# Bounding the number of token-dispatch scatters in flight on the GpSimd queue

A Trainium2 kernel in raw Bass, reviewed for correctness before it was run.

## The reference

~~~python
import numpy as np
import jax
import jax.numpy as jnp
def _softmax(x, axis=-1):
    return jax.nn.softmax(x, axis=axis)
def _gelu(x):
    return jax.nn.gelu(x, approximate=True)
def _silu(x):
    return jax.nn.silu(x)
def _sigmoid(x):
    return jax.nn.sigmoid(x)
def _layernorm(x, axis=-1, eps=1e-05):
    m = jnp.mean(x, axis=axis, keepdims=True)
    v = jnp.var(x, axis=axis, keepdims=True)
    return (x - m) / jnp.sqrt(v + eps)
def _scatter_add(tgt, idx, src, axis=0):
    return tgt.at[idx].add(src)
def _segment_sum(src, seg, n):
    return jax.ops.segment_sum(src, seg, n)
kernel_name = 'mk_pixart_resid_d1_seqx_r4_f05788'
def setup_inputs(seed: int=0):
    np.random.seed(seed)
    _w = jnp.asarray
    def _rec_inputs():
        import jax
        import jax.numpy as jnp
        _rk = jax.random.key(seed)
        x = -0.003379 + 0.9984 * jax.random.normal(jax.random.fold_in(_rk, 1), (2, 1024, 256), jnp.float32)
        _lenS = 1024 - jax.random.randint(jax.random.fold_in(_rk, 7), (2,), 0, max(1, 1024 // 4) + 1, jnp.int32)
        _lenS2 = 154 - jax.random.randint(jax.random.fold_in(_rk, 8), (2,), 0, max(1, 154 // 4) + 1, jnp.int32)
        cond_1024 = -0.0142567 + 1.00875 * jax.random.normal(jax.random.fold_in(_rk, 11), (2, 256), jnp.float32)
        _ctx_1024P = jax.random.normal(jax.random.fold_in(_rk, 12), (2, 16, 256), jnp.float32)
        _ctx_1024c = jax.random.dirichlet(jax.random.fold_in(_rk, 512), 0.3 * jnp.ones((16,), jnp.float32), (2, 154))
        _ctx_1024t = jnp.einsum('bsk,bkd->bsd', _ctx_1024c, _ctx_1024P)
        _ctx_1024t = _ctx_1024t * jax.lax.rsqrt(jnp.mean(jnp.square(_ctx_1024t)) + 1e-12) * 0.953939
        ctx_1024 = -5.72187e-05 + 0.999849 * (_ctx_1024t + 0.3 * jax.random.normal(jax.random.fold_in(_rk, 612), (2, 154, 256), jnp.float32))
        return (x, cond_1024, ctx_1024)
    x, cond_1024, ctx_1024 = _rec_inputs()
    def _L0_xcond_setup():
        import jax, jax.numpy as jnp
        import numpy as np
        B, N, K, D, T = (16, 1024, 16, 256, 3)
        EPS_ATTN = 1e-08
        LN_EPS = 1e-05
        def _ln(x, g, b):
            mu = jnp.mean(x, axis=-1, keepdims=True)
            var = jnp.mean(jnp.square(x - mu), axis=-1, keepdims=True)
            return (x - mu) * jax.lax.rsqrt(var + LN_EPS) * g + b
        key = jax.random.key(seed)
        ks = jax.random.split(key, 16)
        w = lambda k, i, o: jax.random.normal(k, (i, o), jnp.float32) * 0.02
        inp = {'x_cls': jax.random.normal(ks[0], (B, D), jnp.float32), 'x': jax.random.normal(ks[1], (B, N, D), jnp.float32), 'noise': jax.random.normal(ks[2], (B, K, D), jnp.float32), 'q_mu': jax.random.normal(ks[3], (1, 1, D), jnp.float32), 'q_logsig': jax.random.normal(ks[4], (1, 1, D), jnp.float32) * 0.02, 'lnkv_g': jnp.ones((D,), jnp.float32), 'lnkv_b': jnp.zeros((D,), jnp.float32), 'lnq_g': jnp.ones((D,), jnp.float32), 'lnq_b': jnp.zeros((D,), jnp.float32), 'lnm_g': jnp.ones((D,), jnp.float32), 'lnm_b': jnp.zeros((D,), jnp.float32), 'lnp_g': jnp.ones((D,), jnp.float32), 'lnp_b': jnp.zeros((D,), jnp.float32), 'wk': w(ks[5], D, D), 'bk': jnp.zeros((D,), jnp.float32), 'wv': w(ks[6], D, D), 'bv': jnp.zeros((D,), jnp.float32), 'wq': w(ks[7], D, D), 'bq': jnp.zeros((D,), jnp.float32), 'wu': w(ks[8], D, D), 'bu': jnp.zeros((D,), jnp.float32), 'w1': w(ks[9], D, D), 'b1': jnp.zeros((D,), jnp.float32), 'w2': w(ks[10], D, D), 'b2': jnp.zeros((D,), jnp.float32)}
        return inp
    _L0_xcond_all = _L0_xcond_setup()
    _L0_xcond_in = {k: v for k, v in _L0_xcond_all.items() if k in ('q_mu', 'q_logsig', 'lnkv_g', 'lnkv_b', 'lnq_g', 'lnq_b', 'lnm_g', 'lnm_b', 'lnp_g', 'lnp_b', 'wk', 'bk', 'wv', 'bv', 'wq', 'bq', 'wu', 'bu', 'w1', 'b1', 'w2', 'b2')}
    del _L0_xcond_all
    def _L0_ffn_setup():
        import jax, jax.numpy as jnp
        import numpy as np
        E = 32
        H = 256
        I = 128
        G = 8
        TKG = 4
        TOPK = 8
        NSH = 2
        SCALE = 2.5
        key = jax.random.key(seed)
        ks = jax.random.split(key, 10)
        s = 0.02
        return {'hidden_states': jax.random.normal(ks[0], (2, 256, H), jnp.float32), 'gate_w': jax.random.normal(ks[1], (E, H), jnp.float32) * s, 'gate_bias': jax.random.normal(ks[2], (E,), jnp.float32) * s, 'w_gate': jax.random.normal(ks[3], (E, I, H), jnp.float32) * s, 'w_up': jax.random.normal(ks[4], (E, I, H), jnp.float32) * s, 'w_down': jax.random.normal(ks[5], (E, H, I), jnp.float32) * s, 'sh_gate': jax.random.normal(ks[6], (I * NSH, H), jnp.float32) * s, 'sh_up': jax.random.normal(ks[7], (I * NSH, H), jnp.float32) * s, 'sh_down': jax.random.normal(ks[8], (H, I * NSH), jnp.float32) * s}
    _L0_ffn_all = _L0_ffn_setup()
    _L0_ffn_in = {k: v for k, v in _L0_ffn_all.items() if k in ('gate_w', 'gate_bias', 'w_gate', 'w_up', 'w_down', 'sh_gate', 'sh_up', 'sh_down')}
    del _L0_ffn_all
    return {'x': x, 'cond_1024': cond_1024, 'ctx_1024': ctx_1024, 'L0_xcond_q_mu': _L0_xcond_in['q_mu'], 'L0_xcond_q_logsig': _L0_xcond_in['q_logsig'], 'L0_xcond_lnkv_g': _L0_xcond_in['lnkv_g'], 'L0_xcond_lnkv_b': _L0_xcond_in['lnkv_b'], 'L0_xcond_lnq_g': _L0_xcond_in['lnq_g'], 'L0_xcond_lnq_b': _L0_xcond_in['lnq_b'], 'L0_xcond_lnm_g': _L0_xcond_in['lnm_g'], 'L0_xcond_lnm_b': _L0_xcond_in['lnm_b'], 'L0_xcond_lnp_g': _L0_xcond_in['lnp_g'], 'L0_xcond_lnp_b': _L0_xcond_in['lnp_b'], 'L0_xcond_wk': _L0_xcond_in['wk'], 'L0_xcond_bk': _L0_xcond_in['bk'], 'L0_xcond_wv': _L0_xcond_in['wv'], 'L0_xcond_bv': _L0_xcond_in['bv'], 'L0_xcond_wq': _L0_xcond_in['wq'], 'L0_xcond_bq': _L0_xcond_in['bq'], 'L0_xcond_wu': _L0_xcond_in['wu'], 'L0_xcond_bu': _L0_xcond_in['bu'], 'L0_xcond_w1': _L0_xcond_in['w1'], 'L0_xcond_b1': _L0_xcond_in['b1'], 'L0_xcond_w2': _L0_xcond_in['w2'], 'L0_xcond_b2': _L0_xcond_in['b2'], 'L0_ffn_gate_w': _L0_ffn_in['gate_w'], 'L0_ffn_gate_bias': _L0_ffn_in['gate_bias'], 'L0_ffn_w_gate': _L0_ffn_in['w_gate'], 'L0_ffn_w_up': _L0_ffn_in['w_up'], 'L0_ffn_w_down': _L0_ffn_in['w_down'], 'L0_ffn_sh_gate': _L0_ffn_in['sh_gate'], 'L0_ffn_sh_up': _L0_ffn_in['sh_up'], 'L0_ffn_sh_down': _L0_ffn_in['sh_down']}
def reference(x, cond_1024, ctx_1024, L0_xcond_q_mu, L0_xcond_q_logsig, L0_xcond_lnkv_g, L0_xcond_lnkv_b, L0_xcond_lnq_g, L0_xcond_lnq_b, L0_xcond_lnm_g, L0_xcond_lnm_b, L0_xcond_lnp_g, L0_xcond_lnp_b, L0_xcond_wk, L0_xcond_bk, L0_xcond_wv, L0_xcond_bv, L0_xcond_wq, L0_xcond_bq, L0_xcond_wu, L0_xcond_bu, L0_xcond_w1, L0_xcond_b1, L0_xcond_w2, L0_xcond_b2, L0_ffn_gate_w, L0_ffn_gate_bias, L0_ffn_w_gate, L0_ffn_w_up, L0_ffn_w_down, L0_ffn_sh_gate, L0_ffn_sh_up, L0_ffn_sh_down):
    import jax
    import jax.numpy as jnp
    def _L0_xcond_ref(x_cls, x, noise, q_mu, q_logsig, lnkv_g, lnkv_b, lnq_g, lnq_b, lnm_g, lnm_b, lnp_g, lnp_b, wk, bk, wv, bv, wq, bq, wu, bu, w1, b1, w2, b2):
        import jax, jax.numpy as jnp
        import numpy as np
        B, N, K, D, T = (16, 1024, 16, 256, 3)
        EPS_ATTN = 1e-08
        LN_EPS = 1e-05
        def _ln(x, g, b):
            mu = jnp.mean(x, axis=-1, keepdims=True)
            var = jnp.mean(jnp.square(x - mu), axis=-1, keepdims=True)
            return (x - mu) * jax.lax.rsqrt(var + LN_EPS) * g + b
        scale = D ** (-0.5)
        x_in = _ln(x, lnkv_g, lnkv_b)
        k = x_in @ wk + bk
        v = x_in @ wv + bv
        slots = q_mu + jnp.exp(q_logsig) * noise
        for _ in range(T):
            prev = slots
            q = _ln(slots, lnq_g, lnq_b) @ wq + bq
            logits = jnp.einsum('bnd,bkd->bnk', k, q) / scale
            attn = jax.nn.softmax(logits, axis=-1) + EPS_ATTN
            attn = attn / jnp.sum(attn, axis=1, keepdims=True)
            upd = jnp.einsum('bnk,bnd->bkd', attn, v)
            slots = upd @ wu + bu + prev
            h = _ln(slots, lnm_g, lnm_b) @ w1 + b1
            slots = jax.nn.gelu(h, approximate=False) @ w2 + b2 + slots
            slots = _ln(slots + x_cls[:, None, :], lnp_g, lnp_b)
        return slots
    def _L0_ffn_ref(hidden_states, gate_w, gate_bias, w_gate, w_up, w_down, sh_gate, sh_up, sh_down):
        import jax, jax.numpy as jnp
        import numpy as np
        E = 32
        H = 256
        I = 128
        G = 8
        TKG = 4
        TOPK = 8
        NSH = 2
        SCALE = 2.5
        B, S, Hd = hidden_states.shape
        h = hidden_states.reshape(-1, Hd)
        logits = h.astype(jnp.float32) @ gate_w.T
        scores = jax.nn.sigmoid(logits)
        sc = scores + gate_bias
        grp = sc.reshape(-1, G, E // G)
        group_scores = jax.lax.top_k(grp, 2)[0].sum(-1)
        gidx = jax.lax.top_k(group_scores, TKG)[1]
        gmask = jnp.sum(jax.nn.one_hot(gidx, G, dtype=sc.dtype), axis=1)
        smask = jnp.repeat(gmask, E // G, axis=1)
        masked = jnp.where(smask > 0, sc, jnp.zeros_like(sc))
        tki = jax.lax.top_k(masked, TOPK)[1]
        tkw = jnp.take_along_axis(scores, tki, axis=1)
        tkw = tkw / (tkw.sum(-1, keepdims=True) + 1e-20)
        tkw = tkw * SCALE
        combine = (jax.nn.one_hot(tki, E, dtype=tkw.dtype) * tkw[..., None]).sum(1)
        g = jax.nn.silu(jnp.einsum('th,eih->tei', h, w_gate))
        u = jnp.einsum('th,eih->tei', h, w_up)
        routed = jnp.einsum('tei,ehi->th', g * u * combine[:, :, None], w_down)
        sg = jax.nn.silu(h @ sh_gate.T)
        shared = sg * (h @ sh_up.T) @ sh_down.T
        return (routed + shared).reshape(B, S, Hd)
    x = x + _L0_xcond_ref(cond_1024, ctx_1024, _layernorm(x, axis=-1), L0_xcond_q_mu, L0_xcond_q_logsig, L0_xcond_lnkv_g, L0_xcond_lnkv_b, L0_xcond_lnq_g, L0_xcond_lnq_b, L0_xcond_lnm_g, L0_xcond_lnm_b, L0_xcond_lnp_g, L0_xcond_lnp_b, L0_xcond_wk, L0_xcond_bk, L0_xcond_wv, L0_xcond_bv, L0_xcond_wq, L0_xcond_bq, L0_xcond_wu, L0_xcond_bu, L0_xcond_w1, L0_xcond_b1, L0_xcond_w2, L0_xcond_b2)
    x = x + _L0_ffn_ref(_layernorm(x, axis=-1), L0_ffn_gate_w, L0_ffn_gate_bias, L0_ffn_w_gate, L0_ffn_w_up, L0_ffn_w_down, L0_ffn_sh_gate, L0_ffn_sh_up, L0_ffn_sh_down)
    return x
_drawn_inputs = setup_inputs
def setup_inputs(seed=0):
    import zlib
    import numpy as np
    out = dict(_drawn_inputs(seed))
    spreads = {'L0_xcond_lnkv_g': (1.0, 0.6),
     'L0_xcond_lnkv_b': (0.0, 0.8),
     'L0_xcond_lnq_g': (1.0, 0.6),
     'L0_xcond_lnq_b': (0.0, 0.8),
     'L0_xcond_lnm_g': (1.0, 0.6),
     'L0_xcond_lnm_b': (0.0, 0.8),
     'L0_xcond_lnp_g': (1.0, 0.2),
     'L0_xcond_lnp_b': (0.0, 0.1),
     'L0_xcond_bk': (0.0, 0.452),
     'L0_xcond_bv': (0.0, 0.385),
     'L0_xcond_bq': (0.0, 0.8),
     'L0_xcond_bu': (0.0, 0.1),
     'L0_xcond_b1': (0.0, 0.732),
     'L0_xcond_b2': (0.0, 0.1)}
    factors = {'L0_xcond_q_logsig': 8.0,
     'L0_ffn_gate_w': 8.0,
     'L0_ffn_gate_bias': 8.0,
     'L0_ffn_w_gate': 8.0,
     'L0_ffn_w_up': 8.0,
     'L0_ffn_w_down': 8.0,
     'L0_ffn_sh_gate': 5.561,
     'L0_ffn_sh_up': 5.251,
     'L0_ffn_sh_down': 5.318}
    for name, (base, spread) in spreads.items():
        noise = np.random.default_rng([zlib.crc32(name.encode()), seed]).standard_normal(out[name].shape)
        drawn = base * np.exp(spread * noise) if base else spread * noise
        out[name] = jnp.asarray(drawn.astype(out[name].dtype))
    for name, factor in factors.items():
        out[name] = (out[name] * factor).astype(out[name].dtype)
    return out
~~~

## The kernel before

This version passed the check below.

Parts that the change does not touch are left out, as marked.

~~~python
from contextlib import ExitStack
import concourse.bass as bass
from concourse import mybir
F32 = mybir.dt.float32
I32 = mybir.dt.int32
ALU = mybir.AluOpType
ACT = mybir.ActivationFunctionType
AX = mybir.AxisListType
P = 128
BANK = 512
D = 256
DC = D // P
B = 2
S = 1024
T = S // P
Q = S // BANK
TQ = T // Q
NB = B * Q
N_CTX = 154
NH = N_CTX // 2
J = 2 * B
ROUNDS = 3
SHARPEN = float(D) ** 0.5
LN_EPS = 1e-5
ATTN_EPS = 1e-8
EPS_ROW = 96
VW = D + 2
E = 32
I = 128
SHARED = 2
EXPERTS = E + SHARED
EG = 8
GE = E // EG
TOPG = 4
TOPK = 8
ROUTE_SCALE = 2.5
LOW = -3.0e38
STRUCK = -2.0e38
WCOL = 3 * D
CAP = S * B + P
ROW = 304
TOK = D
WTS = D + 1
TILES = T * B * TOPK + E - 1
SPARE = E - 1
XROWS = E * CAP + SPARE * P
CHAINS = 3
ACCROWS = B * S + P
ROWBUFS = 12
YBUFS = 4
LATE = 10
EARLY = E - LATE
MATS = ("wk", "wv", "wqT", "wu", "w1", "w2")
COLS = ("lnkv_g", "lnkv_b", "bk", "bv", "bq", "lnq_g", "lnq_b", "lnm_g", "lnm_b", "b1")
ROWS = ("q_mu", "q_logsig", "bu", "b2", "cond0", "cond1", "lnp_g", "lnp_b")
LOADS = ("ctx", "cols", "rows_q", "rows", "gw", "gb", "shared", *MATS, "x0", "x1", "x2", "x3")
class Tally:
    def __init__(self, sem):
        self.sem, self.n = sem, 0
    def add(self, n=1):
        self.n += n
        return self.n
def build(nc, x, ctx_in, rows_in, bias_in, cols_in, mats_in, gate_wT, experts, out, xrows, accs):
    with ExitStack() as stack:
        def sb(name, shape, dt=F32):
            return stack.enter_context(nc.sbuf_tensor(name, shape, dt))
        def sem(name):
            return stack.enter_context(nc.semaphore(name))
        def per_block(name):
            return [sem(f"{name}{i}") for i in range(NB)]
        def per_pair(name):
            return [sem(f"{name}{b}") for b in range(B)]
        xs = sb("xs", [P, B * T, D])
        tokrow = sb("tokrow", [P, B * T, ROW])
        slots = tokrow[:, :, 0:D]
        hat = sb("hat", [P, B * T, D])
        hatT = [sb(f"hatT{b}", [P, DC, S]) for b in range(B)]
        arena = sb("arena", [P, E * WCOL])
        shared = sb("shared", [P, SHARED * WCOL])
        ident = sb("ident", [P, P])
        mats = sb("mats", [P, len(MATS), DC, D])
        rows = sb("rows", [P, len(ROWS), D])
        cols = sb("cols", [P, len(COLS), DC])
        expls = sb("expls", [P, D])
        def place(buffer, at, *dims):
            n = 1
            for d in dims:
                n *= d
            flat = buffer[:, at:at + n]
            if len(dims) == 2:
                return flat.rearrange("p (a b) -> p a b", a=dims[0])
            return flat
        def part(buffer, at, *dims):
            n = 1
            for d in dims:
                n *= d
            flat = buffer.rearrange("p a b -> p (a b)")[:, at:at + n]
            if len(dims) == 2:
                return flat.rearrange("p (a b) -> p a b", a=dims[0])
            return flat
        ctx = place(arena[0:NH, :], 0, J, D)
        ctxT = place(arena, J * D, DC, J * NH)
        kT, vT, kq_raw = (place(arena, J * D + (1 + i) * DC * J * NH, DC, J * NH) for i in range(3))
        tail = EARLY * WCOL
        attn = [place(arena, tail + b * 2 * S, 2, S) for b in range(B)]
        kq = place(arena, tail + 4 * S, DC, J * NH)
        values = place(arena[0:NH, :], tail + 4 * S + DC * J * NH, J, VW)
        at = tail + 4 * S + DC * J * NH + J * VW
        vscaled = [place(arena, at + b * 2 * VW, 2, VW) for b in range(B)]
        w1g = place(arena, at + J * VW, DC, D)
        qk_bias = sb("qk_bias", [NH, J])
        b1g = sb("b1g", [P, DC])
        gel = [part(hat[:, i * TQ:(i + 1) * TQ, :], 0, DC, BANK) for i in range(NB)]
        eps_ones = sb("eps_ones", [NH, P])
        ROWSETS = B * T + J
        CTX = slice(B * T, ROWSETS)
        stat = sb("stat", [P, ROWSETS, 6])
        mv = sb("mv", [P, ROWSETS, 2])
        var_eps = sb("var_eps", [P, ROWSETS])
        rstd = sb("rstd", [P, ROWSETS])
        minus_half = sb("minus_half", [P, ROWSETS])
        total = sb("total", [P, B * T])
        variance = sb("variance", [P, B * T])
        neg_mean = sb("neg_mean", [P, ROWSETS])
        shift = sb("shift", [P, ROWSETS])
        rowmax = sb("rowmax", [NH, J, Q])
        shifted = sb("shifted", [NH, J])
        expbias = sb("expbias", [NH, J])
        rowsum = sb("rowsum", [NH, J, Q])
        rowtotal = sb("rowtotal", [NH, J])
        rrow = sb("rrow", [NH, J])
        rden = sb("rden", [P, B * T])
        gwT = sb("gwT", [P, DC, E])
        gbias = sb("gbias", [P, E])
        score, biased, masked, chosen, spot = (part(mats[:, i, :, :], 0, B * T, E) for i in range(5))
        pair_hi = sb("pair_hi", [P, TQ, EG, 2])
        pair_lo = sb("pair_lo", [P, TQ, EG, 2])
        gtop = sb("gtop", [P, TQ, EG])
        gsec = sb("gsec", [P, TQ, EG])
        gscore = sb("gscore", [P, TQ, EG + TOPG])
        gbest = sb("gbest", [P, TQ, 8])
        gleft = sb("gleft", [P, TQ, EG + TOPG])
        gmask = sb("gmask", [P, TQ, EG])
        ebest = sb("ebest", [P, TQ, 8])
        wsum = sb("wsum", [P, TQ])
        wnorm = sb("wnorm", [P, TQ])
        tri = sb("tri", [P, P])
        upto = sb("upto", [E, E])
        ones = sb("ones", [P, P])
        expert_iota = sb("expert_iota", [P, E])
        first_row = sb("first_row", [P, E])
        hundreds = sb("hundreds", [E, TOPK * 2])
        tile_iota = sb("tile_iota", [P, TILES + 1])
        tile_start = sb("tile_start", [P, TILES + 1])
        block_sum = sb("block_sum", [P, NB, E])
        spot8 = sb("spot8", [P, B * T, TOPK])
        place_of = sb("place_of", [P, B * T, TOPK], I32)
        above = sb("above", [E, TOPK * 2])
        tiles_of_e = sb("tiles_of_e", [E, 1])
        upto_e = sb("upto_e", [E, 1])
        step_e = sb("step_e", [E, 1])
        step_wide = sb("step_wide", [E, P])
        passed = sb("passed", [E, TILES + 1])
        expert_of = sb("expert_of", [P, TILES + 1])
        weight_at = sb("weight_at", [P, TILES + 1], I32)
        row_at = sb("row_at", [P, TILES + 1], I32)
        pad_at = sb("pad_at", [P, E], I32)
        padrow = sb("padrow", [P, ROW])
        rowbuf = [part(hat[:, :, :], i * ROW, ROW) for i in range(ROWBUFS)]
        ybuf = [part(hatT[0][:, :, :], i * D, D) for i in range(YBUFS)]
        turned_row = [part(mats[:, MATS.index("w2"), :, :], i * D, D) for i in range(2)]
        silu, act, actT = ([part(mats[:, j, :, :], i * I, I) for i in range(2)] for j in range(3))
        own_weight = sb("own_weight", [P, TILES])
        picked = sb("picked", [P, 2, E])
        back = [[tokrow.rearrange("p t r -> p (t r)")[:, i * TQ * D:(i + 1) * TQ * D] for i in range(NB)],
                [part(hat[:, :, :], i * TQ * D, TQ * D) for i in range(NB)],
                [part(hatT[i // Q][:, :, :], (i % Q) * TQ * D, TQ * D) for i in range(NB)]]
        ps = stack.enter_context(nc.psum_tensor("ps", [P, 8 * BANK], F32))
        landed = {name: sem(f"ld_{name}") for name in LOADS}
        pool_setup, pool_seq = sem("pool_setup"), sem("pool_seq")
        dve_seq, dve_setup = sem("dve_seq"), sem("dve_setup")
        expls_ready = sem("expls_ready")
        ctx_moments, ctx_rstd, ctx_normed = sem("ctx_moments"), sem("ctx_rstd"), sem("ctx_normed")
        ctx_turned, ctxT_ready = sem("ctx_turned"), sem("ctxT_ready")
        k_sum, kT_ready, v_sum, vT_ready = sem("k_sum"), sem("kT_ready"), sem("v_sum"), sem("vT_ready")
        kq_sum, kq_ready, kq_raw_ready = sem("kq_sum"), sem("kq_ready"), sem("kq_raw_ready")
        qk_sum, qk_ready = sem("qk_sum"), sem("qk_ready")
        w1g_ready, b1_sum, b1g_ready = sem("w1g_ready"), sem("b1_sum"), sem("b1g_ready")
        wu_sum, values_ready, eps_sum, eps_ready = sem("wu_sum"), sem("values_ready"), sem("eps_sum"), sem("eps_ready")
        cond_ready = sem("cond_ready")
        moments_ready = per_pair("moments")
        rstd_ready = per_pair("rstd")
        slots_ready = per_pair("slots")
        squared = per_pair("squared")
        shift_ready = per_pair("shift")
        normed = per_pair("normed")
        turned = per_pair("turned")
        hatT_ready = per_pair("hatT")
        first_mm = per_block("first_mm")
        max_ready = per_pair("max")
        bias_ready = per_pair("bias")
        exp_done = per_pair("exp")
        vscaled_ready = per_pair("vscaled")
        attended = per_block("attended")
        banks_read = per_block("banks_read")
        slots_mean = per_pair("slots_mean")
        mid_mean = per_block("mid_mean")
        conditioned = per_pair("conditioned")
        gelu_done = per_pair("gelu")
        second_mm = per_pair("second_mm")
        added, copied, gate_sum, scored = sem("added"), sem("copied"), sem("gate_sum"), sem("scored")
        masked_ready, weighed, ranked, placed = sem("masked_ready"), sem("weighed"), sem("ranked"), sem("placed")
        dispatched = per_block("dispatched")
        consts, padrow_ready = sem("consts"), sem("padrow_ready")
        weights_in, cleared, spare_in, pads_in = sem("weights_in"), sem("cleared"), sem("spare_in"), sem("pads_in")
        counted, stepped, summed_steps, steps_ready = sem("counted"), sem("stepped"), sem("summed_steps"), sem("steps_ready")
        spread, pads_ready, tables_ready = sem("spread"), sem("pads_ready"), sem("tables_ready")
# ... lines 218 to 242 left out
        def row(name, p=P):
            return rows[0:p, ROWS.index(name), :]
        def col(name, c):
            i = COLS.index(name)
            return cols[:, i, c:c + 1]
        def expert_columns(e, n):
            return arena[:, e * WCOL:(e + n) * WCOL].rearrange("p (e c) -> p e c", e=n)
        TABLE_BANKS = banks_of(NB - 1)
        SETUP_END = -(-(J * D + 4 * DC * J * NH) // WCOL)
        def sync_program():
            sy = nc.sync
            def load_mat(name):
                i = MATS.index(name)
                sy.dma_start(mats[:, i, :, :], mats_in[:, i, :, :]).then_inc(landed[name], 16)
            def load_x(i):
                b, q = divmod(i, Q)
                sy.dma_start(xs[:, set_of(i), :],
                             x[b, q * BANK:(q + 1) * BANK, :].rearrange("(t p) d -> p t d", p=P)
                             ).then_inc(landed[f"x{i}"], 16)
            sy.dma_start(ctx[:, :, :], ctx_in.rearrange("b (h n) d -> n (b h) d", h=2)).then_inc(landed["ctx"], 16)
            load_x(0)
            load_mat("wk")
            load_mat("wqT")
            load_x(1)
            load_mat("wv")
            load_mat("wu")
            load_x(2)
            load_mat("w1")
            load_mat("w2")
            load_x(3)
            sy.dma_start(gwT[:, :, :], gate_wT).then_inc(landed["gw"], 16)
            sy.dma_start(shared.rearrange("p (e c) -> p e c", e=SHARED),
                         experts[E:EXPERTS].rearrange("e p c -> p e c")).then_inc(landed["shared"], 16)
            def load_experts(e, n):
                sy.dma_start(expert_columns(e, n), experts[e:e + n].rearrange("e p c -> p e c")
                             ).then_inc(weights_in, 16)
            load_experts(SETUP_END, 6)
            load_experts(SETUP_END + 6, 6)
            load_experts(SETUP_END + 12, EARLY - SETUP_END - 12)
            sy.wait_ge(padrow_ready, 2)
            for c in range(CHAINS):
                sy.dma_start(accs[c].rearrange("(n p) d -> p n d", p=P),
                             padrow[:, 0:D].rearrange("p (o d) -> p o d", o=1).to_broadcast([P, ACCROWS // P, D])
                             ).then_inc(cleared, 16)
            sy.dma_start(xrows[E * CAP:XROWS, :].rearrange("(n p) r -> p n r", p=P),
                         padrow.rearrange("p (o r) -> p o r", o=1).to_broadcast([P, SPARE, ROW])
                         ).then_inc(spare_in, 16)
            sy.wait_ge(qk_ready, 1)
            sy.wait_ge(values_ready, J)
            load_experts(0, SETUP_END)
            for i in range(NB):
                sy.wait_ge(first_mm[i], 4 * ROUNDS)
            load_experts(EARLY, LATE // 2)
            load_experts(EARLY + LATE // 2, LATE - LATE // 2)
            sy.wait_ge(pads_ready, 1)
            for e in range(0, E, 4):
                _, at = nc.values_load_multi_w_load_instructions(
                    pad_at[0:1, e:e + 4], engines=[mybir.EngineType.SP], min_val=0, max_val=XROWS - P,
                    skip_runtime_bounds_check_because="an expert has at most all tokens")
                for a in at:
                    sy.dma_start(xrows[bass.ds(a, P), :], padrow[:, :]).then_inc(pads_in, 16)
            sy.wait_ge(tables_ready, 3)
            for i in range(NB):
                sy.wait_ge(dispatched[i], 16 * TQ * TOPK)
            sy.wait_ge(pads_in, 16 * E)
            sy.wait_ge(spare_in, 16)
            sy.wait_ge(sh_down, 2 * NB)
            for s in range(TILES):
                if s % 4 == 0:
                    _, at = nc.values_load_multi_w_load_instructions(
                        row_at[0:1, s:s + 4], engines=[mybir.EngineType.SP], min_val=0, max_val=XROWS - P,
                        skip_runtime_bounds_check_because="tiles past the last one are spare")
                if s >= ROWBUFS:
                    p = s - ROWBUFS
                    sy.wait_ge(chained[p % CHAINS], 16 * (p // CHAINS + 1))
                sy.dma_start(rowbuf[s % ROWBUFS], xrows[bass.ds(at[s % 4], P), :]).then_inc(row_in[s % ROWBUFS], 16)
            for c in range(CHAINS):
                sy.wait_ge(chained[c], 16 * ((TILES - 1 - c) // CHAINS + 1))
            for i in range(NB):
                for c in range(CHAINS):
                    sy.dma_start(back[c][i].rearrange("p (t d) -> p t d", t=TQ),
                                 accs[c][i * BANK:(i + 1) * BANK, :].rearrange("(t p) d -> p t d", p=P)
                                 ).then_inc(back_in[i], 16)
            for i in range(NB):
                sy.wait_ge(out_ready, i + 1)
                b, q = divmod(i, Q)
                sy.dma_start(out[b, q * BANK:(q + 1) * BANK, :].rearrange("(t p) d -> p t d", p=P),
                             xs[:, set_of(i), :]).then_inc(out_stored, 16)
            sy.wait_ge(out_stored, 16 * NB)
        def gpsimd_program():
            gp = nc.gpsimd
            seq = Tally(pool_seq)
            gp.memset(ident[:, :], 0.0).then_inc(pool_seq, 1)
            gp.wait_ge(pool_seq, seq.add())
            gp.affine_select(out=ident[:, :], in_=ident[:, :], compare_op=ALU.not_equal, fill=1.0, base=0,
                             pattern=[[-1, P]], channel_multiplier=1).then_inc(pool_setup, 1)
            gp.memset(minus_half[:, :], -0.5).then_inc(pool_seq, 1)
            gp.wait_ge(pool_seq, seq.add())
            for b in range(B):
                gp.memset(vscaled[b][:, :, :], 0.0).then_inc(pool_setup, 1)
                gp.memset(attn[b][:, 0, :], 1.0).then_inc(pool_setup, 1)
            gp.memset(padrow[:, :], 0.0).then_inc(pool_seq, 1)
            gp.wait_ge(pool_seq, seq.add())
            gp.iota(padrow[:, TOK:TOK + 1].bitcast(I32), pattern=[[0, 1]], base=B * S, channel_multiplier=1
                    ).then_inc(padrow_ready, 2)
            def context_rstd():
                gp.wait_ge(ctx_moments, 1)
                gp.tensor_tensor(rstd[0:NH, CTX], var_eps[0:NH, CTX], minus_half[0:NH, CTX], ALU.pow
                                 ).then_inc(ctx_rstd, 1)
            def from_moments(i, k):
                gp.wait_ge(moments_ready[i // Q], past(i, k - 1))
                gp.tensor_tensor(rstd[:, set_of(i)], var_eps[:, set_of(i)], minus_half[:, set_of(i)], ALU.pow
                                 ).then_inc(rstd_ready[i // Q], 1)
            def shift_means(i):
                gp.tensor_tensor(shift[:, set_of(i)], neg_mean[:, set_of(i)], rstd[:, set_of(i)], ALU.mult
                                 ).then_inc(shift_ready[i // Q], 1)
            def from_squares(i, n):
                gp.wait_ge(squared[i // Q], past(i, n))
                gp.tensor_scalar(var_eps[:, set_of(i)], variance[:, set_of(i)], D ** -3.0, LN_EPS, ALU.mult, ALU.add
                                 ).then_inc(pool_seq, 1)
                gp.wait_ge(pool_seq, seq.add())
                gp.tensor_tensor(rstd[:, set_of(i)], var_eps[:, set_of(i)], minus_half[:, set_of(i)], ALU.pow
                                 ).then_inc(pool_seq, 1)
                gp.wait_ge(pool_seq, seq.add())
                if n % 2 == 0:
                    gp.wait_ge(slots_mean[i // Q], past(i, n // 2))
                else:
                    gp.wait_ge(mid_mean[i], n + 1)
                shift_means(i)
            def from_tokens(i):
                gp.wait_ge(moments_ready[i // Q], past(i, 1 + ROUNDS))
                gp.tensor_tensor(rstd[:, set_of(i)], var_eps[:, set_of(i)], minus_half[:, set_of(i)], ALU.pow
                                 ).then_inc(pool_seq, 1)
                gp.wait_ge(pool_seq, seq.add())
                shift_means(i)
            def condition(i, r):
                gp.wait_ge(normed[i // Q], past(i, 2 * r + 1, TQ))
                if r == 0:
                    gp.wait_ge(cond_ready, 1)
                gp.tensor_tensor(slots[:, set_of(i), :], slots[:, set_of(i), :],
                                 row(f"cond{i // Q}").rearrange("p (o d) -> p o d", o=1).to_broadcast([P, TQ, D]),
                                 ALU.add).then_inc(conditioned[i // Q], 1)
            def constants():
                gp.memset(tri[:, :], 1.0).then_inc(pool_seq, 1)
                gp.memset(upto[:, :], 1.0).then_inc(pool_seq, 1)
                gp.wait_ge(pool_seq, seq.add(2))
                gp.affine_select(out=tri[:, :], in_=tri[:, :], compare_op=ALU.is_gt, fill=0.0, base=0,
                                 pattern=[[1, P]], channel_multiplier=-1).then_inc(consts, 1)
                gp.affine_select(out=upto[:, :], in_=upto[:, :], compare_op=ALU.is_ge, fill=0.0, base=0,
                                 pattern=[[1, E]], channel_multiplier=-1).then_inc(consts, 1)
                gp.memset(ones[:, :], 1.0).then_inc(consts, 1)
                gp.memset(tokrow[:, :, WTS + E:ROW], 0.0).then_inc(consts, 1)
                gp.iota(tokrow[:, :, TOK].bitcast(I32), pattern=[[P, B * T]], base=0, channel_multiplier=1
                        ).then_inc(consts, 1)
                for table, step, base in ((expert_iota, 1, 0), (first_row, CAP, 1), (hundreds, P, 0),
                                          (tile_iota, 1, 0), (tile_start, P, 0)):
                    gp.iota(table[:, :], pattern=[[step, table.shape[1]]], base=base, channel_multiplier=0,
                            allow_small_or_imprecise_dtypes=True).then_inc(consts, 1)
            def dispatch(i, step):
                if step == 0:
                    gp.wait_ge(placed, i + 1)
                    gp.wait_ge(weighed, i + 1)
                    gp.wait_ge(normed[i // Q], past(i, 2 * ROUNDS, TQ))
                g = i * TQ + step // 4
                for k in (2 * (step % 4), 2 * (step % 4) + 1):
                    gp.indirect_dma_start(
                        out=xrows[:, :], out_offset=bass.IndirectOffsetOnAxis(ap=place_of[:, g, k:k + 1], axis=0),
                        in_=tokrow[:, g, :], in_offset=None).then_inc(dispatched[i], 16)
            context_rstd()
            from_moments(0, 1)
            from_moments(1, 1)
            from_squares(0, 0)
            from_moments(2, 1)
            from_squares(1, 0)
            from_moments(3, 1)
            from_squares(2, 0)
            from_squares(3, 0)
            constants()
            from_squares(0, 1)
            from_squares(1, 1)
            condition(0, 0)
            from_squares(2, 1)
            from_moments(0, 2)
            condition(1, 0)
            from_squares(0, 2)
            from_squares(3, 1)
            from_moments(1, 2)
            condition(2, 0)
            from_squares(1, 2)
            from_moments(2, 2)
            from_squares(2, 2)
            condition(3, 0)
            from_squares(0, 3)
            from_squares(1, 3)
            from_moments(3, 2)
            condition(0, 1)
            condition(1, 1)
            from_squares(3, 2)
            from_moments(0, 3)
            from_squares(0, 4)
            from_moments(1, 3)
            from_squares(1, 4)
            from_squares(0, 5)
            from_squares(1, 5)
            condition(0, 2)
            condition(1, 2)
            from_squares(2, 3)
            from_moments(0, 4)
            condition(2, 1)
            from_squares(3, 3)
            from_tokens(0)
            condition(3, 1)
            from_moments(1, 4)
            from_moments(2, 3)
            from_squares(2, 4)
            dispatch(0, 0)
            dispatch(0, 1)
            dispatch(0, 2)
            from_tokens(1)
            dispatch(0, 3)
            from_moments(3, 3)
            dispatch(0, 4)
            dispatch(0, 5)
            from_squares(3, 4)
            dispatch(0, 6)
            dispatch(0, 7)
            dispatch(0, 8)
            dispatch(0, 9)
            dispatch(0, 10)
            dispatch(0, 11)
            dispatch(0, 12)
            dispatch(0, 13)
            dispatch(0, 14)
            from_squares(2, 5)
            from_squares(3, 5)
            dispatch(0, 15)
            dispatch(1, 0)
            dispatch(1, 1)
            condition(2, 2)
            dispatch(1, 2)
            dispatch(1, 3)
            condition(3, 2)
            dispatch(1, 4)
            from_moments(2, 4)
            dispatch(1, 5)
            dispatch(1, 6)
            dispatch(1, 7)
            from_moments(3, 4)
            dispatch(1, 8)
            from_tokens(2)
            dispatch(1, 9)
            dispatch(1, 10)
            from_tokens(3)
            dispatch(1, 11)
            dispatch(1, 12)
            dispatch(1, 13)
            dispatch(1, 14)
            dispatch(1, 15)
            dispatch(2, 0)
            dispatch(2, 1)
            dispatch(2, 2)
            dispatch(2, 3)
            dispatch(2, 4)
            dispatch(2, 5)
            dispatch(2, 6)
            dispatch(2, 7)
            dispatch(2, 8)
            dispatch(2, 9)
            dispatch(2, 10)
            dispatch(2, 11)
            dispatch(2, 12)
            dispatch(2, 13)
            dispatch(2, 14)
            dispatch(2, 15)
            dispatch(3, 0)
            dispatch(3, 1)
            dispatch(3, 2)
            dispatch(3, 3)
            dispatch(3, 4)
            dispatch(3, 5)
            dispatch(3, 6)
            dispatch(3, 7)
            dispatch(3, 8)
            dispatch(3, 9)
            dispatch(3, 10)
            dispatch(3, 11)
            dispatch(3, 12)
            dispatch(3, 13)
            dispatch(3, 14)
            dispatch(3, 15)
            gp.wait_ge(cleared, 16 * CHAINS)
            for s in range(TILES):
                c = s % CHAINS
                if s >= CHAINS:
                    gp.wait_ge(chained[c], 16 * (s // CHAINS))
                gp.wait_ge(y_ready, s + 1)
                gp.indirect_dma_start(
                    out=accs[c][:, :],
                    out_offset=bass.IndirectOffsetOnAxis(ap=rowbuf[s % ROWBUFS][:, TOK:TOK + 1].bitcast(I32), axis=0),
                    in_=ybuf[s % YBUFS], in_offset=None, compute_op=ALU.add).then_inc(chained[c], 16)
        def vector_program():
            ve = nc.vector
            seq = Tally(dve_seq)
            ve.memset(eps_ones[:, :], ATTN_EPS).then_inc(dve_setup, 1)
            ve.memset(values[:, :, D:VW], 1.0).then_inc(dve_setup, 1)
            ve.memset(gscore[:, :, EG:], LOW).then_inc(dve_seq, 1)
            seq.add()
            def moments(tiles, source, signal, parts=P):
                a, z = tiles[0], tiles[-1] + 1
                for g in tiles:
                    ve.bn_stats(stat[0:parts, g, :], source(g)).then_inc(dve_seq, 1)
                ve.wait_ge(dve_seq, seq.add(len(tiles)))
                for g in tiles:
                    ve.bn_aggr(mv[0:parts, g, :], stat[0:parts, g, :]).then_inc(dve_seq, 1)
                ve.wait_ge(dve_seq, seq.add(len(tiles)))
                ve.tensor_scalar(neg_mean[0:parts, a:z], mv[0:parts, a:z, 0], -1.0, None, ALU.mult)
                ve.tensor_scalar_add(var_eps[0:parts, a:z], mv[0:parts, a:z, 1], LN_EPS).then_inc(signal, 1)
            def affine(i, source, gain, bias, n):
                for g in tiles_of(i):
                    ve.scalar_tensor_tensor(out=slots[:, g, :], in0=source[:, g, :], scalar=mv[:, g, 0:1], in1=gain,
                                            op0=ALU.subtract, op1=ALU.mult).then_inc(dve_seq, 1)
                done = seq.add(TQ)
                ve.wait_ge(rstd_ready[i // Q], past(i, n))
                for k, g in enumerate(tiles_of(i)):
                    ve.wait_ge(dve_seq, done - TQ + 1 + k)
                    ve.scalar_tensor_tensor(out=slots[:, g, :], in0=slots[:, g, :], scalar=rstd[:, g:g + 1], in1=bias,
                                            op0=ALU.mult, op1=ALU.add, accum_out=total[:, g:g + 1]
                                            ).then_inc(slots_ready[i // Q], 1)
                if n < ROUNDS:
                    ve.wait_ge(slots_ready[i // Q], past(i, n, TQ))
                    negative_means(set_of(i), slots_mean[i // Q])
# ... lines 574 to 640 left out
            def add_tokens(i):
# ... lines 642 to 645 left out
                moments(tiles_of(i), lambda g: xs[:, g, :], moments_ready[i // Q])
            def step(instruction):
                instruction.then_inc(dve_seq, 1)
                ve.wait_ge(dve_seq, seq.add())
            def choose(i):
                ts = set_of(i)
                ve.wait_ge(scored, i + 1)
                if i == 0:
                    ve.wait_ge(landed["gb"], 16)
                step(ve.tensor_tensor(biased[:, ts, :], score[:, ts, :],
                                      gbias[:, :].rearrange("p (o e) -> p o e", o=1).to_broadcast([P, TQ, E]),
                                      ALU.add))
# ... lines 658 to 662 left out
                seq.add()
                step(ve.tensor_tensor(lo4, four[:, :, :, 0], four[:, :, :, 1], ALU.min))
                ve.tensor_tensor(top, hi4[:, :, 0], hi4[:, :, 1], ALU.max).then_inc(dve_seq, 1)
                ve.tensor_tensor(sec, hi4[:, :, 0], hi4[:, :, 1], ALU.min).then_inc(dve_seq, 1)
                seq.add(2)
                step(ve.tensor_tensor(lo4[:, :, 0], lo4[:, :, 0], lo4[:, :, 1], ALU.max))
                step(ve.tensor_tensor(sec, sec, lo4[:, :, 0], ALU.max))
                step(ve.tensor_tensor(gscore[:, :, 0:EG], gtop[:, :, :], gsec[:, :, :], ALU.add))
                for t in range(TQ):
                    ve.max(gbest[:, t, :], gscore[:, t, :]).then_inc(dve_seq, 1)
                ve.wait_ge(dve_seq, seq.add(TQ))
                step(ve.memset(gbest[:, :, TOPG:], LOW))
                for t in range(TQ):
                    ve.match_replace(gleft[:, t, :], gbest[:, t, :], gscore[:, t, :], STRUCK).then_inc(dve_seq, 1)
                ve.wait_ge(dve_seq, seq.add(TQ))
                step(ve.tensor_tensor(gmask[:, :, :], gleft[:, :, 0:EG], gscore[:, :, 0:EG], ALU.not_equal))
                step(ve.tensor_tensor(
                    masked[:, ts, :].rearrange("p t (g v) -> p (t g) v", g=EG),
                    biased[:, ts, :].rearrange("p t (g v) -> p (t g) v", g=EG),
# ... lines 682 to 688 left out
                ve.wait_ge(dve_seq, seq.add(TQ))
                step(ve.tensor_tensor(masked[:, ts, :], chosen[:, ts, :], masked[:, ts, :], ALU.not_equal))
                ve.reduce_sum(block_sum[:, i, :], masked[:, ts, :].rearrange("p t e -> p e t"), AX.X
                              ).then_inc(masked_ready, 1)
            def weigh(i):
                ts = set_of(i)
                step(ve.tensor_tensor(chosen[:, ts, :], masked[:, ts, :], score[:, ts, :], ALU.mult))
                step(ve.reduce_sum(wsum[:, :], chosen[:, ts, :], AX.X))
                step(ve.tensor_scalar_add(wsum[:, :], wsum[:, :], 1e-20))
                step(ve.reciprocal(wnorm[:, :], wsum[:, :]))
                step(ve.tensor_scalar(wnorm[:, :], wnorm[:, :], ROUTE_SCALE, None, ALU.mult))
                ve.tensor_tensor(tokrow[:, ts, WTS:WTS + E], chosen[:, ts, :],
                                 wnorm[:, :].rearrange("p (t o) -> p t o", o=1).to_broadcast([P, TQ, E]), ALU.mult
# ... lines 702 to 717 left out
            def tabulate_pads():
                ve.wait_ge(counted, 1)
                ve.scalar_tensor_tensor(out=pad_at[:, :], in0=bank(TABLE_BANKS[0])[:, 0:E], scalar=-1.0,
                                        in1=first_row[:, :], op0=ALU.add, op1=ALU.add).then_inc(pads_ready, 1)
                step(ve.tensor_scalar(above[:, :], hundreds[:, :], bank(TABLE_BANKS[1])[0:E, 0:1], None, ALU.is_lt))
                ve.reduce_sum(tiles_of_e[:, :], above[:, :], AX.X).then_inc(stepped, 1)
                ve.wait_ge(stepped, 1)
                step(ve.tensor_scalar(step_e[:, :], tiles_of_e[:, :], -float(P), float(CAP), ALU.mult, ALU.add))
                ve.tensor_scalar(step_wide[:, :], ones[0:E, :], step_e[:, 0:1], None, ALU.mult).then_inc(steps_ready, 1)
            def tabulate_steps():
                ve.wait_ge(summed_steps, 1)
                step(ve.tensor_copy(upto_e[:, :], bank(TABLE_BANKS[1])[0:E, 1:2]))
                ve.tensor_scalar(passed[:, :], tile_iota[0:E, :], upto_e[:, 0:1], None, ALU.is_ge
                                 ).then_inc(steps_ready, 1)
# ... lines 732 to 1585 left out
def kernel(**inputs):
# ... lines 1587 to 1609 left out
    args = [nc.dram_tensor(f"in_{n}", v.shape, F32, kind="ExternalInput").ap() for n, v in arrays.items()]
    out = nc.dram_tensor("out", (B, S, D), F32, kind="ExternalOutput").ap()
    xrows = nc.dram_tensor("xrows", (XROWS, ROW), F32, kind="Internal").ap()
    accs = [nc.dram_tensor(f"acc{c}", (ACCROWS, D), F32, kind="Internal").ap() for c in range(CHAINS)]
# ... lines 1614 to 1617 left out
~~~

## The change

The dispatch phase scatters each block's token rows into `xrows` with 32 indirect DMAs per block, all issued from GpSimd. The change limits how many of a block's scatters are outstanding. A running number `sent` is computed for each scatter, and from the fifth on GpSimd waits on `dispatched[i]` until the scatter `IN_FLIGHT` places earlier is done. The scatters then run as a sliding window of four, and the final count that the sync engine waits for stays the same.

~~~diff
--- before.py
+++ after.py
@@ -48,8 +48,9 @@
 ACCROWS = B * S + P
 ROWBUFS = 12
 YBUFS = 4
 LATE = 10
+IN_FLIGHT = 4
 EARLY = E - LATE
 MATS = ("wk", "wv", "wqT", "wu", "w1", "w2")
 COLS = ("lnkv_g", "lnkv_b", "bk", "bv", "bq", "lnq_g", "lnq_b", "lnm_g", "lnm_b", "b1")
 ROWS = ("q_mu", "q_logsig", "bu", "b2", "cond0", "cond1", "lnp_g", "lnp_b")
@@ -404,8 +405,11 @@
                     gp.wait_ge(weighed, i + 1)
                     gp.wait_ge(normed[i // Q], past(i, 2 * ROUNDS, TQ))
                 g = i * TQ + step // 4
                 for k in (2 * (step % 4), 2 * (step % 4) + 1):
+                    sent = step // 4 * TOPK + k
+                    if sent >= IN_FLIGHT:
+                        gp.wait_ge(dispatched[i], 16 * (sent - IN_FLIGHT + 1))
                     gp.indirect_dma_start(
                         out=xrows[:, :], out_offset=bass.IndirectOffsetOnAxis(ap=place_of[:, g, k:k + 1], axis=0),
                         in_=tokrow[:, g, :], in_offset=None).then_inc(dispatched[i], 16)
             context_rstd()
~~~

## The check

The check is the build for the chip, then a run in the instruction-level simulator with its race detector on. The run must end, and the outputs must be finite and agree with the reference within bounds. The ways it can end:

A. it passes
B. a data race: two accesses to the same memory (SBUF, PSUM or DRAM) that nothing orders, a PSUM bank conflict among them
C. a semaphore race: a wait that different increments can meet, or an increment or clear that is not ordered with a wait and can change what the wait sees
D. deadlock or hang: instructions wait on each other for ever, whether the build finds the cycle, the simulator stops, or the run times out
E. NaN or inf turns up in an output or on the way
F. wrong values: finite, but they differ from the reference by more than the check allows
G. a read of memory that was never written or still holds another tile's data, or an access out of bounds
H. the build refuses the kernel: no space, an operand or instruction that the hardware rules do not allow, or a check of the builder such as low-precision accumulation
I. the chip stops the program with an error

## The review, before the run

**Numbering and totals.** `T = 8`, `Q = 2` and `TQ = 4`, so `dispatch(i, 0..15)` issues 16 × 2 = 32 scatters per block. `sent = step // 4 * TOPK + k` runs 0 to 31 in program order: each group of four steps covers k = 0..7, and the next group adds 8. Calls for one block appear in step order, and blocks do not interleave. Each scatter still adds 16, so `sy.wait_ge(dispatched[i], 16 * TQ * TOPK)` still sees exactly 512.

**Reachability.** Before scatter `sent`, `16 * sent` increments have been issued and the wait asks for `16 * (sent - 3)`. For `sent = 4` that is 16 of 64; for `sent = 31` it is 448 of 496. The scatters need nothing further from GpSimd once issued, so the wait can always be met. Other GpSimd work such as `from_squares(2, 5)` is delayed but not put in a cycle.

**Data.** `tokrow`, `place_of` and `xrows` keep their old ordering. Step 0 waits on `placed`, `weighed` and `normed`, and the readers of `xrows` wait for the full 512 plus `pads_in` and `spare_in`. The new wait releases no buffer and gates no read, so no new data race appears. Shapes, dtypes and numerics are untouched.

**What the new wait means: the least trusted place.** Take `sent = 4`. Scatters 0, 1, 2 and 3 are all issued, with nothing between them, and all carry `.then_inc(dispatched[i], 16)`. Then comes `gp.wait_ge(dispatched[i], 16 * (sent - IN_FLIGHT + 1))`, which is `wait_ge(…, 16)`. Up to 64 increments can arrive, and the wait asks for any 16 of them.

It could be met by scatter 0, by scatter 2, or by four engine completions from each of the four. The Trainium skill's DMA page says that a DMA's 16 increments come from engines that finish independently. It also says that two in-flight DMAs sharing one semaphore can satisfy an intermediate count before the earlier one has landed, and asks for one semaphore per in-flight slot.

The same holds at every later step. At `sent = 5` the wait is for 32 with up to 80 increments issued, and the previous wait did not establish which scatter finished. Being on one GpSimd queue does not order the completions either. The wait sits on the issuing engine, but issue order is not completion order.

**How the rest of the kernel handles this.** The visible waits on DMA counts avoid this form:
- `row_in[s % ROWBUFS]` has one semaphore per slot.
- `chained[c]` has one scatter outstanding, because GpSimd waits for `16 * (s // CHAINS)` before issuing the next.
- `cleared`, `pads_in`, `spare_in` and `out_stored` are waited for at their full totals.
- `dispatched[i]` itself was previously waited for only at 512.

The changed line is the only visible wait on a partial DMA count with several producers in flight. As a throttle it does no numerical harm: the values would come out right whichever scatter met it. A race detector that checks semaphores does not ask whether harm follows, however. It sees a threshold that different increments can meet.

**What could save it.** If the detector treats scatters of one GpSimd queue as finishing in issue order, each threshold names exactly one scatter and the kernel passes. No line in the kernel establishes that order. A window of four semaphores indexed by `sent % IN_FLIGHT`, each waited for before its next use, would remove the doubt.

**Chances.** A 0.20, B 0.03, C 0.72, D 0.02, E 0.005, F 0.01, G 0.005, H 0.005, I 0.005.

Forecast: C

## The result

The version failed with a semaphore race.

~~~text
SemaphoreRace: Pool (I-1893) waits for semaphore $200 dispatched0 >= 16, which can be met by Pool (I-1881) (incremented it to 16) and also by Pool (I-1890) (incremented it to 64): on hardware the wait may pass after either.
~~~

## The repair

A later version passed the same check. Against the failing version:

~~~diff
--- before.py
+++ after.py
@@ -43,19 +43,19 @@
 WTS = D + 1
 TILES = T * B * TOPK + E - 1
 SPARE = E - 1
 XROWS = E * CAP + SPARE * P
 CHAINS = 3
 ACCROWS = B * S + P
 ROWBUFS = 12
 YBUFS = 4
 LATE = 10
-IN_FLIGHT = 4
+LANES = 4
 EARLY = E - LATE
 MATS = ("wk", "wv", "wqT", "wu", "w1", "w2")
 COLS = ("lnkv_g", "lnkv_b", "bk", "bv", "bq", "lnq_g", "lnq_b", "lnm_g", "lnm_b", "b1")
 ROWS = ("q_mu", "q_logsig", "bu", "b2", "cond0", "cond1", "lnp_g", "lnp_b")
 LOADS = ("ctx", "cols", "rows_q", "rows", "gw", "gb", "shared", *MATS, "x0", "x1", "x2", "x3")
 class Tally:
     def __init__(self, sem):
         self.sem, self.n = sem, 0
     def add(self, n=1):
@@ -205,19 +205,19 @@
         attended = per_block("attended")
         banks_read = per_block("banks_read")
         slots_mean = per_pair("slots_mean")
         mid_mean = per_block("mid_mean")
         conditioned = per_pair("conditioned")
         gelu_done = per_pair("gelu")
         second_mm = per_pair("second_mm")
         added, copied, gate_sum, scored = sem("added"), sem("copied"), sem("gate_sum"), sem("scored")
         masked_ready, weighed, ranked, placed = sem("masked_ready"), sem("weighed"), sem("ranked"), sem("placed")
-        dispatched = per_block("dispatched")
+        dispatched = [sem(f"dispatched{i}") for i in range(LANES)]
         consts, padrow_ready = sem("consts"), sem("padrow_ready")
         weights_in, cleared, spare_in, pads_in = sem("weights_in"), sem("cleared"), sem("spare_in"), sem("pads_in")
         counted, stepped, summed_steps, steps_ready = sem("counted"), sem("stepped"), sem("summed_steps"), sem("steps_ready")
         spread, pads_ready, tables_ready = sem("spread"), sem("pads_ready"), sem("tables_ready")
         sh_gate, sh_up, sh_silued, sh_acted = sem("sh_gate"), sem("sh_up"), sem("sh_silued"), sem("sh_acted")
         sh_down, sh_added = sem("sh_down"), sem("sh_added")
         row_in = [sem(f"row_in{i}") for i in range(ROWBUFS)]
         row_turned, row_copied, gate_up_done, silu_done = sem("row_turned"), sem("row_copied"), sem("gate_up"), sem("silu_done")
         own_ready, act_ready, act_turned, actT_ready = sem("own"), sem("act_ready"), sem("act_turned"), sem("actT_ready")
@@ -297,20 +297,20 @@
             load_experts(EARLY + LATE // 2, LATE - LATE // 2)
             sy.wait_ge(pads_ready, 1)
             for e in range(0, E, 4):
                 _, at = nc.values_load_multi_w_load_instructions(
                     pad_at[0:1, e:e + 4], engines=[mybir.EngineType.SP], min_val=0, max_val=XROWS - P,
                     skip_runtime_bounds_check_because="an expert has at most all tokens")
                 for a in at:
                     sy.dma_start(xrows[bass.ds(a, P), :], padrow[:, :]).then_inc(pads_in, 16)
             sy.wait_ge(tables_ready, 3)
-            for i in range(NB):
-                sy.wait_ge(dispatched[i], 16 * TQ * TOPK)
+            for lane in range(LANES):
+                sy.wait_ge(dispatched[lane], 16 * (B * T * TOPK // LANES))
             sy.wait_ge(pads_in, 16 * E)
             sy.wait_ge(spare_in, 16)
             sy.wait_ge(sh_down, 2 * NB)
             for s in range(TILES):
                 if s % 4 == 0:
                     _, at = nc.values_load_multi_w_load_instructions(
                         row_at[0:1, s:s + 4], engines=[mybir.EngineType.SP], min_val=0, max_val=XROWS - P,
                         skip_runtime_bounds_check_because="tiles past the last one are spare")
                 if s >= ROWBUFS:
@@ -400,24 +400,24 @@
                     gp.iota(table[:, :], pattern=[[step, table.shape[1]]], base=base, channel_multiplier=0,
                             allow_small_or_imprecise_dtypes=True).then_inc(consts, 1)
             def dispatch(i, step):
                 if step == 0:
                     gp.wait_ge(placed, i + 1)
                     gp.wait_ge(weighed, i + 1)
                     gp.wait_ge(normed[i // Q], past(i, 2 * ROUNDS, TQ))
                 g = i * TQ + step // 4
                 for k in (2 * (step % 4), 2 * (step % 4) + 1):
-                    sent = step // 4 * TOPK + k
-                    if sent >= IN_FLIGHT:
-                        gp.wait_ge(dispatched[i], 16 * (sent - IN_FLIGHT + 1))
+                    lap, lane = divmod(g * TOPK + k, LANES)
+                    if lap:
+                        gp.wait_ge(dispatched[lane], 16 * lap)
                     gp.indirect_dma_start(
                         out=xrows[:, :], out_offset=bass.IndirectOffsetOnAxis(ap=place_of[:, g, k:k + 1], axis=0),
-                        in_=tokrow[:, g, :], in_offset=None).then_inc(dispatched[i], 16)
+                        in_=tokrow[:, g, :], in_offset=None).then_inc(dispatched[lane], 16)
             context_rstd()
             from_moments(0, 1)
             from_moments(1, 1)
             from_squares(0, 0)
             from_moments(2, 1)
             from_squares(1, 0)
             from_moments(3, 1)
             from_squares(2, 0)
             from_squares(3, 0)
~~~

## Which parts matter

Each of these was run through the same check:

- the repair without its part at lines 214 to 214 (from `dispatched = per_block("dispatched")`) of the failing version: passed the check
- the repair without its part at lines 306 to 307 (from `for i in range(NB):`) of the failing version: passed the check

## Why

**The fault.** Every scatter of a block raises one semaphore: `.then_inc(dispatched[i], 16)`. The added throttle then waits for a partial count of it: `gp.wait_ge(dispatched[i], 16 * (sent - IN_FLIGHT + 1))`.

**The arithmetic.** In block 0, `sent` counts 0, 1, 2, 3 with no wait on `dispatched[0]`, so four scatters are issued back to back. At `sent = 4` the threshold is 16 × (4 − 4 + 1) = 16, and no other `sent` of that block waits for 16. At that point up to 4 × 16 = 64 increments can arrive, and no wait orders the four completions.

The message carries these numbers. It says `dispatched0 >= 16` can be met by the instruction that "incremented it to 16" and also by the one that "incremented it to 64". Counted in sixteens, those are the first and the fourth scatter of block 0. The wait is meant to say that scatter 0 is done, but increments of later scatters can help to satisfy it.

Later steps have the same form: at `sent = 5` the wait is for 32 with 80 issued. The printed message names only the wait for 16.

**What the repair changes.** `lap, lane = divmod(g * TOPK + k, LANES)` gives each scatter one of four semaphores. `gp.wait_ge(dispatched[lane], 16 * lap)` comes before each scatter with `lap` above 0. At that wait exactly `lap` scatters have been issued on the lane, so the threshold equals everything issued there, and only full completion of the lane's last scatter can meet it.

Each lane therefore has at most one scatter in flight, and all four lanes together at most four. This is a cure rather than silence: the window of four that the code set out to have now holds. It also runs across block borders, where the failing version issued the first four scatters of each block without a wait on `dispatched[i]`.

**Which lines count.** Each of two parts was left out of the repair in its own run, and both runs passed.
- The declaration: `per_block` makes `NB = B * Q = 4` semaphores and `LANES` is 4, so the old list has the same length.
- The sync engine's final wait: the old form asks for 16 × 4 × 8 = 512 on each of four semaphores, and the new one for 16 × (2 × 8 × 8 // 4) = 512.

Both parts are renamings while `NB` equals `LANES`; with another lane count the final wait would have to change, and with more lanes the declaration too (not run). The cure thus lies in the `dispatch` hunk: the `divmod`, the wait on `lap`, and the increment on `dispatched[lane]`. Replacing `IN_FLIGHT` by `LANES` only supplies the constant.

**The other way out.** The kernel before the change shows no partial wait on `dispatched` and passed, so dropping the throttle also removes the race.

**Not settled.** Leaving out both parts together was not run. Nothing shown says whether limiting the scatters to four gains anything.

## On a chip

The early pass is real on a chip: the Trainium skill's DMA page says that a DMA's 16 increments come from engines that finish independently, and that two DMAs in flight on one semaphore can meet a threshold before the earlier one has landed. In the code shown the partial wait guards no data, because the sync engine reads `xrows` only after the full 512 on every `dispatched` semaphore, so the expected effect is a looser throttle and not wrong values. No chip run is shown.

## The review in hindsight

The forecast was right, and for the cause that the tool printed. The deciding step was to count issued increments against the threshold at the first trip that waits: "Up to 64 increments can arrive, and the wait asks for any 16 of them." Those are the 16 and the 64 of the message.

The second useful step was to separate issue order from completion order on the one GpSimd queue. That answered the only argument for a pass that the review names.

Comparing with `chained[c]` and `row_in[s % ROWBUFS]` showed the form that the kernel already used safely. The suggested remedy, four semaphores indexed by `sent % IN_FLIGHT` and each waited for before its next use, is in substance the repair. No real flaw shows.

## What to carry to other kernels

When a change adds a sliding window over DMAs, compare each wait's threshold with the total of increments that any engine can have issued on that semaphore by then. If the total is larger, several DMAs may be able to meet the wait, and being issued from one queue does not order their completions. Give each slot of the window its own semaphore and wait for everything issued on it before using the slot again. The final wait for 512, the full total on each semaphore, passed the check both before the change and in the repair.
